# A change to a kernel

A Trainium2 kernel in raw Bass. Each change is traced through the code before it is run; then its result is given, and at the end why.

## The reference

~~~python
import numpy as np
import jax
import jax.numpy as jnp
def _softmax(x, axis=-1):
    return jax.nn.softmax(x, axis=axis)
def _gelu(x):
    return jax.nn.gelu(x, approximate=True)
def _silu(x):
    return jax.nn.silu(x)
def _sigmoid(x):
    return jax.nn.sigmoid(x)
def _layernorm(x, axis=-1, eps=1e-05):
    m = jnp.mean(x, axis=axis, keepdims=True)
    v = jnp.var(x, axis=axis, keepdims=True)
    return (x - m) / jnp.sqrt(v + eps)
def _scatter_add(tgt, idx, src, axis=0):
    return tgt.at[idx].add(src)
def _segment_sum(src, seg, n):
    return jax.ops.segment_sum(src, seg, n)
kernel_name = 'mk_gnn_resnorm_d1_gnn_r8_1e75c5'
def setup_inputs(seed: int=0):
    np.random.seed(seed)
    _w = jnp.asarray
    def _rec_inputs():
        import jax
        import jax.numpy as jnp
        _gk = jax.random.key(seed)
        x = -0.000202 + 1 * jax.random.normal(jax.random.fold_in(_gk, 1), (6250, 128), jnp.float32)
        _s = jax.random.randint(jax.random.fold_in(_gk, 2), (50000,), 0, 6250, jnp.int32)
        _d = jax.random.randint(jax.random.fold_in(_gk, 3), (50000,), 0, 6250, jnp.int32)
        _loop = jnp.arange(6250, dtype=jnp.int32)
        src = jnp.concatenate([_s, _d, _loop])
        dst = jnp.concatenate([_d, _s, _loop])
        _o = jnp.argsort(dst, stable=True)
        src = src[_o]
        dst = dst[_o]
        edge_attr_128 = -4.21973e-05 + 0.999841 * jax.random.normal(jax.random.fold_in(_gk, 11), (106250, 128), jnp.float32)
        return (x, src, dst, edge_attr_128)
    x, src, dst, edge_attr_128 = _rec_inputs()
    def _L0_gnn_setup():
        import jax, jax.numpy as jnp
        import numpy as np
        N_NODES = 6250
        N_EDGES = 75000
        F = 128
        LOG2 = np.float32(np.log(2.0))
        def shifted_softplus(x):
            return jax.nn.softplus(x) - LOG2
        key = jax.random.key(seed)
        k1, k2, k3, k4, k5 = jax.random.split(key, 5)
        nodes = jax.random.normal(k1, (N_NODES, F), dtype=jnp.float32)
        edges = jax.random.normal(k2, (N_EDGES, F), dtype=jnp.float32)
        edge_index = jax.random.randint(k3, (2, N_EDGES), 0, N_NODES, dtype=jnp.int32)
        W1 = jax.random.normal(k4, (F, F), dtype=jnp.float32) * np.float32(1.0 / np.sqrt(F))
        W2 = jax.random.normal(k5, (F, F), dtype=jnp.float32) * np.float32(1.0 / np.sqrt(F))
        b1 = jnp.zeros((F,), dtype=jnp.float32)
        b2 = jnp.zeros((F,), dtype=jnp.float32)
        return {'nodes': nodes, 'edges': edges, 'edge_index': edge_index, 'W1': W1, 'b1': b1, 'W2': W2, 'b2': b2}
    _L0_gnn_all = _L0_gnn_setup()
    _L0_gnn_in = {k: v for k, v in _L0_gnn_all.items() if k in ('W1', 'b1', 'W2', 'b2')}
    del _L0_gnn_all
    return {'x': x, 'src': src, 'dst': dst, 'edge_attr_128': edge_attr_128, 'L0_gnn_W1': _L0_gnn_in['W1'], 'L0_gnn_b1': _L0_gnn_in['b1'], 'L0_gnn_W2': _L0_gnn_in['W2'], 'L0_gnn_b2': _L0_gnn_in['b2']}
def reference(x, src, dst, edge_attr_128, L0_gnn_W1, L0_gnn_b1, L0_gnn_W2, L0_gnn_b2):
    import jax
    import jax.numpy as jnp
    def _L0_gnn_ref(nodes, edges, edge_index, W1, b1, W2, b2):
        import jax, jax.numpy as jnp
        import numpy as np
        N_NODES = 6250
        N_EDGES = 75000
        F = 128
        LOG2 = np.float32(np.log(2.0))
        def shifted_softplus(x):
            return jax.nn.softplus(x) - LOG2
        x = shifted_softplus(edges @ W1 + b1)
        x = x @ W2 + b2
        receiver = edge_index[0]
        sender = edge_index[1]
        msg = nodes[sender] * x
        out = jax.ops.segment_sum(msg, receiver, num_segments=nodes.shape[0])
        return out
    edge_index = jnp.stack([src, dst])
    x = _layernorm(x + _L0_gnn_ref(x, edge_attr_128, edge_index, L0_gnn_W1, L0_gnn_b1, L0_gnn_W2, L0_gnn_b2), axis=-1)
    return x
_drawn_inputs = setup_inputs
def setup_inputs(seed=0):
    import zlib
    import numpy as np
    out = dict(_drawn_inputs(seed))
    spreads = {'L0_gnn_b1': (0.0, 0.1), 'L0_gnn_b2': (0.0, 0.1)}
    factors = {}
    for name, (base, spread) in spreads.items():
        noise = np.random.default_rng([zlib.crc32(name.encode()), seed]).standard_normal(out[name].shape)
        drawn = base * np.exp(spread * noise) if base else spread * noise
        out[name] = jnp.asarray(drawn.astype(out[name].dtype))
    for name, factor in factors.items():
        out[name] = (out[name] * factor).astype(out[name].dtype)
    return out
~~~

## The kernel

This version passes the check below. Parts that the changes do not touch are left out, as marked.

~~~python
import math
from contextlib import ExitStack
from itertools import groupby
import numpy as np
import concourse.bass as bass
from concourse import mybir
P = 128
TILES = 4
GROUP = P * TILES
DEPTH = 4
ROUND = 4
COLS = ROUND * TILES
LN2 = math.log(2.0)
EPS = 1e-5
SPLITS = 3
BLOCKS = 49
KINDS = BLOCKS + 1
WIDTH = P + 4
CHUNKS = (52, 52, 52, 36, 16)
SIGMAS = 5.5
DRIFT = 60
FILL_ROWS = 12
ENGINES = 16
BUFFERS = 2
ITEM_TILES = 6
ITEM_BLOCKS = 4
REGIONS = 4
HOTS = 4
def gnn_program(nc, x, src, dst, edge, w1, b1, w2, b2, out):
    fp32, bf16 = mybir.dt.float32, mybir.dt.bfloat16
    i32, u16, u8 = mybir.dt.int32, mybir.dt.uint16, mybir.dt.uint8
    ALU, ACT, AX = mybir.AluOpType, mybir.ActivationFunctionType, mybir.AxisListType
    nodes, feat = x.shape
    edges = edge.shape[0]
    assert feat == P and -(-nodes // P) == BLOCKS
    groups = -(-edges // GROUP)
    whole = edges // GROUP
    assert groups == whole + 1 and sum(CHUNKS) == groups
    last_start = edges - GROUP
    repeated = whole * GROUP - last_start
    max_base = nodes - P
    late_groups = groups - P
    tail = nodes - P * (BLOCKS - 1)
    rounds = groups // ROUND
    chunk_n = len(CHUNKS)
    max_cols = max(CHUNKS) * TILES
    max_rounds = max(CHUNKS) // ROUND
    def first_group(c):
        return sum(CHUNKS[:c])
    def chunk_of(g):
        return next(c for c in range(chunk_n) if g < first_group(c + 1))
    def loops(c, b, margin):
        n0, n1 = (first_group(h) * GROUP * nodes / edges for h in (c, c + 1))
        low = max(b * P, n0 - margin if c else 0)
        return max(0, min((b + 1) * P, nodes, n1 + margin) - low)
    def share(c, b):
        n = CHUNKS[c] * GROUP - (repeated if c == chunk_n - 1 else 0)
        return n * (edges - nodes) / edges * min(P, nodes - b * P) / nodes
    def tiles_of(c, b):
        if b == BLOCKS:
            return 2 if c == chunk_n - 1 else 0
        mean = share(c, 0)
        most = mean + SIGMAS * math.sqrt(mean) + loops(c, min(b, BLOCKS - 2), DRIFT)
        return math.ceil(most / P)
    def cap(c, b):
        return P * tiles_of(c, b)
    def least(c, b):
        mean = share(c, b)
        low = max(0, mean - SIGMAS * math.sqrt(mean) + loops(c, b, -DRIFT))
        return cap(c, b) - math.ceil((cap(c, b) - low) / FILL_ROWS) * FILL_ROWS
    def extra(c):
        n = [tiles_of(c, b) for b in range(BLOCKS)]
        more = [b for b in range(BLOCKS) if n[b] > min(n)]
        assert max(n) == min(n) + 1 and more == list(range(more[0], more[0] + len(more)))
        return min(n), more[0], len(more)
    def rows_of(c):
        return sum(cap(c, b) for b in range(KINDS))
    buffer_rows = max(rows_of(c) for c in range(chunk_n))
    def chunk_row(c):
        return c % BUFFERS * buffer_rows
    def block_row(c, b):
        return chunk_row(c) + sum(cap(c, a) for a in range(b))
    sorted_rows = BUFFERS * buffer_rows + max(CHUNKS) * GROUP
    items = []
    for c in range(chunk_n):
        for k, same in groupby(range(BLOCKS), lambda b: tiles_of(c, b)):
            same = list(same)
            n = min(ITEM_TILES // k, ITEM_BLOCKS)
            items += [(c, b, min(n, same[-1] + 1 - b), k) for b in same[::n]]
    first_item = [next(i for i, item in enumerate(items) if item[0] == c) for c in range(chunk_n)]
    first_item.append(len(items))
    ctx = ExitStack()
    with ctx:
        def sb(name, shape, dtype):
            return ctx.enter_context(nc.sbuf_tensor(name, shape, dtype))
        def bank(name):
            return ctx.enter_context(nc.psum_tensor(name, [P, GROUP], fp32))
        def sem(name):
            return ctx.enter_context(nc.semaphore(name))
        def sems(name, n):
            return [sem(f"{name}{k}") for k in range(n)]
        messages = nc.dram_tensor("messages", (sorted_rows, WIDTH), fp32, kind="Internal").ap()
        dst_ids = nc.dram_tensor("dst_ids", (groups, GROUP), u8, kind="Internal").ap()
        dst_full = nc.dram_tensor("dst_full", (groups, GROUP), u16, kind="Internal").ap()
        src_ids = nc.dram_tensor("src_ids", (groups, GROUP), u16, kind="Internal").ap()
        spare = -(-(BLOCKS * P + 1 + P - nodes) // FILL_ROWS)
        table_rows = nodes + spare * FILL_ROWS
        table = nc.dram_tensor("table", (table_rows, feat), fp32, kind="Internal").ap()
        ident = sb("ident", [P, P], fp32)
        lower = sb("lower", [P, P], fp32)
        strict = sb("strict", [P, P], bf16)
        ones = sb("ones", [P, P], bf16)
        ones_f = sb("ones_f", [P, P], fp32)
        one = sb("one", [P, 1], fp32)
        eps = sb("eps", [P, 1], fp32)
        lane = sb("lane", [P, 1], fp32)
        lane_row = sb("lane_row", [P, chunk_n * P], fp32)
        kind_row = sb("kind_row", [P, KINDS], bf16)
        zeros = sb("zeros", [P, FILL_ROWS * WIDTH], fp32)
        w1_sb = sb("w1_sb", [P, P], fp32)
        w2_sb = sb("w2_sb", [P, P], fp32)
        b1_col = sb("b1_col", [P, 1], fp32)
        b1_neg = sb("b1_neg", [P, 1], fp32)
        b1_rows = sb("b1_rows", [P, P], fp32)
        b2_bc = sb("b2_bc", [P, P], fp32)
        b2_part = sb("b2_part", [P, SPLITS, P], bf16)
        b2_rest = sb("b2_rest", [P, SPLITS, P], fp32)
        b2_sum = sb("b2_sum", [P, 2, P], bf16)
        b2_rows = sb("b2_rows", [P, TILES, P], bf16)
        id_n = (P, late_groups)
        id_in = [sb(f"id_in{k}", [n, 2, GROUP], i32) for k, n in enumerate(id_n)]
        id_out = [sb(f"id_out{k}", [n, GROUP], u8) for k, n in enumerate(id_n)]
        src_f = [sb(f"src_f{k}", [n, GROUP], fp32) for k, n in enumerate(id_n)]
        repeated_ids = sb("repeated_ids", [1, repeated], i32)
        lo = sb("lo", [P, 2], fp32)
        hi = sb("hi", [P, 2], fp32)
        base_f = sb("base_f", [P, 2], fp32)
        base_diag = sb("base_diag", [P, groups], fp32)
        span = sb("span", [P, 2], fp32)
        outside = sb("outside", [P, 2], fp32)
        outside_any = sb("outside_any", [P, 1], fp32)
        base_row = sb("base_row", [1, groups], i32)
        over = sb("over", [1, chunk_n, 2 * BLOCKS], fp32)
        most_row = sb("most_row", [1, chunk_n, BLOCKS], fp32)
        least_row = sb("least_row", [1, BUFFERS, BLOCKS], fp32)
        over_any = sb("over_any", [1, 1], fp32)
        flag = sb("flag", [1, 1], i32)
        node_i = sb("node_i", [P, groups * TILES], i32)
        block_of = sb("block_of", [P, groups * TILES], bf16)
        lane_of = sb("lane_of", [P, groups * TILES], fp32)
        kind_hot = sb("kind_hot", [P, 2, max_cols * KINDS], bf16)
        by8 = sb("by8", [P, max_rounds, 8, KINDS], bf16)
        counts = sb("counts", [P, 2, max_rounds, KINDS], bf16)
        counts_so_far = sb("counts_so_far", [P, 2, max_rounds, KINDS], bf16)
        equal = sb("equal", [P, 2, max_rounds, COLS], bf16)
        earlier = sb("earlier", [P, max_rounds, COLS], bf16)
        offset = sb("offset", [P, 2, max_cols], fp32)
        chosen = sb("chosen", [P, COLS, KINDS], fp32)
        rank_sum = sb("rank_sum", [P, 2, COLS], fp32)
        row_idx = sb("row_idx", [P, groups * TILES], i32)
        edge_sb = sb("edge_sb", [P, DEPTH, TILES, feat], fp32)
        edge_t = sb("edge_t", [P, 2, GROUP], fp32)
# ... lines 163 to 232 left out
        x_summed = sem("x_summed")
        x_dst_ready = sem("x_dst_ready")
        w_ready = sem("w_ready")
        msg_ready = sem("msg_ready")
        lane_put = sem("lane_put")
        scattered = sems("scattered", DEPTH)
        region_in = sems("region_in", REGIONS)
        hot_ready = sem("hot_ready")
        y_summed = sem("y_summed")
        y_added = sem("y_added")
        stats_ready = sem("stats_ready")
        mean_var_ready = sem("mean_var_ready")
        std_ready = sem("std_ready")
        rstd_ready = sem("rstd_ready")
        shift_ready = sem("shift_ready")
        norm_ready = sem("norm_ready")
        out_saved = sem("out_saved")
        flag_ready = sem("flag_ready")
        g_arrived = sem("g_arrived")
        g_table_set = sem("g_table_set")
        g_ids_ready = sem("g_ids_ready")
        g_ids_saved = sem("g_ids_saved")
        g_edge_in = sem("g_edge_in")
        g_rows_in = sem("g_rows_in")
        g_cols_in = sem("g_cols_in")
        g_idx_ready = sem("g_idx_ready")
        g_gathered = sem("g_gathered")
        g_gathers_started = sem("g_gathers_started")
        g_adds_started = sem("g_adds_started")
        g_transposed = sem("g_transposed")
        g_edge_t = sem("g_edge_t")
        g_h = sem("g_h")
        g_abs = sem("g_abs")
        g_exp = sem("g_exp")
        g_log = sem("g_log")
        g_soft = sem("g_soft")
        g_w = sem("g_w")
        g_msg = sem("g_msg")
        g_src_col = sem("g_src_col")
        g_same = sem("g_same")
        g_to_trash = sem("g_to_trash")
        g_add_idx = sem("g_add_idx")
        g_comb = sem("g_comb")
        g_summed = sem("g_summed")
        g_added = sem("g_added")
        g_y_in = sem("g_y_in")
        g_stats = sem("g_stats")
        g_mean_var = sem("g_mean_var")
        g_std = sem("g_std")
        g_rstd = sem("g_rstd")
        g_shift = sem("g_shift")
        g_norm = sem("g_norm")
        g_out_saved = sem("g_out_saved")
        block = ctx.enter_context(nc.Block())
        steps = groups + 4
        loop_items = first_item[chunk_n - 1]
        item_step = []
        for c in range(chunk_n - 1):
            n = first_item[c + 1] - first_item[c]
            begin = first_group(c + 1) + 8
            stretch = CHUNKS[c + 1] - (9 if c < chunk_n - 2 else 2)
            item_step += [begin + i * stretch // n for i in range(n)]
        items_at = {s: [i for i in range(loop_items) if item_step[i] == s]
                    for s in range(steps + 8)}
        assert all(sum(items[i][2] for i in mine) <= ITEM_BLOCKS and len(mine) <= min(HOTS, REGIONS)
                   for mine in items_at.values())
        last_step = max(steps, max(item_step) + 2)
        last_n = items[-1][2]
        out_stores = len(items) - loop_items + (last_n > 1)
        def slot(g):
            return g % DEPTH, g // DEPTH
        def scattered_by(g):
            return [16 * TILES * ((g - b) // DEPTH + 1) for b in range(DEPTH)]
        def columns(c):
            return slice(first_group(c) * TILES, first_group(c + 1) * TILES)
        def hot_view(c):
            n = CHUNKS[c] * TILES
            return kind_hot[:, c % 2, 0:KINDS * n].rearrange("p (n b) -> p n b", b=KINDS)
        def out_views(b0, n):
            return out[b0 * P:(b0 + n) * P, :].rearrange("(b l) f -> l b f", l=P)
        def fills(c, rows_at_once):
            found = []
            for (low, high), same in groupby(range(BLOCKS), lambda b: (least(c, b), cap(c, b))):
                same = list(same)
                for b in same[::ENGINES]:
                    n = min(ENGINES, same[-1] + 1 - b)
                    place = messages[block_row(c, b):block_row(c, b + n), :].rearrange(
                        "(b r) w -> b r w", b=n)
                    step = rows_at_once if n > 1 else high - low
                    for r0 in range(low, high, step):
                        r1 = min(high, r0 + step)
                        found.append((
                            place[:, r0:r1, :].rearrange("b (m r) w -> b m (r w)", r=FILL_ROWS),
                            zeros[0:n, :].unsqueeze(1).broadcast_to(
                                [n, (r1 - r0) // FILL_ROWS, FILL_ROWS * WIDTH])))
            r0, r1 = chunk_row(c) + rows_of(c), chunk_row(c) + buffer_rows
            if r1 > r0:
                r = (r1 - r0) // 32
                assert r <= FILL_ROWS
                found.append((messages[r0:r1, :].rearrange("(p r) w -> p (r w)", p=32),
                              zeros[0:32, 0:r * WIDTH]))
            return found
        fills_of = [fills(c, FILL_ROWS * (4 if c else 100)) for c in range(BUFFERS)]
        def lane_parts(k):
            j0, j1 = k * P * TILES, (k * P + id_n[k]) * TILES
            both = [(c, slice(max(j0, columns(c).start), min(j1, columns(c).stop))) for c in range(chunk_n)]
            return [(c, part) for c, part in both if part.start < part.stop]
        def region_view(i):
            c, b, n, k = items[i]
            return messages[block_row(c, b):block_row(c, b + n), :].rearrange(
                "(b p k) w -> p b (k w)", b=n, p=P)
        def region_tile(i):
            c, b, n, k = items[i]
            return region[:, i % REGIONS, 0:n * k, :].rearrange("p (b k) w -> p b (k w)", b=n)
        def last_bank(i):
            return (ps_y, ps_t, ps_h[0], ps_h[1])[(i - loop_items) % 4]
        def counted_at(c):
            return first_group(c) // ROUND + 2
        def ranks_until(r):
            return r + sum(counted_at(c) < r for c in range(chunk_n))
        PIECES = 8
        piece_at = {}
        for c in range(chunk_n - 1):
            every = max(1, (CHUNKS[c] - 12) // PIECES)
            for j in range(PIECES):
                piece_at[first_group(c) + 4 + j * every] = (c + 1, j)
        @block.sync
        def _(sp):
            ids = (dst, src)
            def load_ids(k, j, arrived):
                if k == 0:
                    sp.dma_start(id_in[0][:, j, :], ids[j][0:P * GROUP].rearrange("(p e) -> p e", p=P)
                                 ).then_inc(arrived, 16)
                    return
                for p0, n in ((0, 64), (64, late_groups - 65)):
                    e0 = (P + p0) * GROUP
                    sp.dma_start(id_in[1][p0:p0 + n, j, :],
                                 ids[j][e0:e0 + n * GROUP].rearrange("(p e) -> p e", p=n)
                                 ).then_inc(arrived, 16)
                last = id_in[1][late_groups - 1:late_groups, j, :]
                if j == 0:
                    sp.dma_start(last, dst[last_start:edges].rearrange("(p e) -> p e", p=1)
                                 ).then_inc(arrived, 16)
                else:
                    sp.wait_ge(repeated_set, 1)
                    sp.dma_start(last[:, 0:repeated], repeated_ids[:, :]).then_inc(arrived, 16)
                    sp.dma_start(last[:, repeated:GROUP],
                                 src[last_start + repeated:edges].rearrange("(p e) -> p e", p=1)
                                 ).then_inc(arrived, 16)
            def save_ids(k):
                sp.wait_ge(ids_ready, k + 1)
                sp.dma_start(dst_ids[k * P:k * P + id_n[k], :], id_out[k][:, :]).then_inc(ids_saved, 16)
            def load_edges(g):
                b, rnd = slot(g)
                if g >= DEPTH:
                    sp.wait_ge(transposed, g - DEPTH + 1)
                start = last_start if g == whole else g * GROUP
                sp.dma_start(edge_sb[:, b, :, :].rearrange("p q f -> p (q f)"),
                             edge[start:start + GROUP, :].rearrange("(p q) f -> p (q f)", q=TILES)
                             ).then_inc(edge_in[b], 16)
            def load_rows(g):
                b, rnd = slot(g)
                if g >= DEPTH:
                    sp.wait_ge(onehot_ready, g - DEPTH + 1)
                if g in (0, P):
                    sp.wait_ge(ids_saved, 16 * (g // P + 1))
                sp.dma_start(id_rows[:, b, :],
                             dst_ids[g:g + 1, :].broadcast_to([P, GROUP])).then_inc(rows_in[b], 16)
            def load_window(g):
                b, rnd = slot(g)
                if g in (0, P):
                    sp.wait_ge(base_ready, g // P + 1)
                base = sp.value_load(base_row[0:1, g:g + 1], min_val=0, max_val=max_base)
                if g >= DEPTH:
                    sp.wait_ge(x_summed, g - DEPTH + 1)
                sp.dma_start(window_x[:, b, :], x[bass.ds(base, P), :]).then_inc(window_in[b], 16)
            def load_region(i):
                c = items[i][0]
                if i == first_item[c]:
                    for d, n in enumerate(scattered_by(first_group(c + 1) - 1)):
                        sp.wait_ge(scattered[d], n)
                if i >= REGIONS:
                    sp.wait_ge(y_summed, i - REGIONS + 1)
                sp.dma_start(region_tile(i), region_view(i)).then_inc(region_in[i % REGIONS], 16)
            load_ids(0, 0, dst_in[0])
            load_ids(0, 1, src_in[0])
            sp.dma_start(w1_sb[:, :], w1).then_inc(weights_in, 16)
            load_edges(0)
            load_edges(1)
            sp.dma_start(b1_col[:, :], b1.rearrange("(p o) -> p o", o=1)).then_inc(weights_in, 16)
            sp.dma_start(w2_sb[:, :], w2).then_inc(weights_in, 16)
# ... lines 424 to 436 left out
            for s in range(last_step):
# ... lines 438 to 452 left out
                if s >= 4 and todo:
                    c, place, zero = todo.pop(0)
                    sp.dma_start(place, zero).then_inc(prefilled[c], 16)
            assert not todo
            for i in range(loop_items, len(items)):
# ... lines 458 to 480 left out
            def general_path():
                sp.drain().then_inc(g_arrived, 1)
                sp.wait_ge(g_arrived, 5)
                sp.dma_start(table[0:nodes, :].rearrange("(p r) f -> p (r f)", p=125),
                             x.rearrange("(p r) f -> p (r f)", p=125)).then_inc(g_table_set, 16)
                sp.dma_start(table[nodes:table_rows, :].rearrange("(p r) f -> p (r f)", r=FILL_ROWS),
                             zeros[0:spare, 0:FILL_ROWS * feat]).then_inc(g_table_set, 16)
                sp.wait_ge(g_ids_saved, 64)
                general(0)
# ... lines 490 to 505 left out
        def _(pool):
            pool.memset(repeated_ids[:, :], BLOCKS * P).then_inc(repeated_set, 1)
            pool.memset(zeros[:, :], 0.0).then_inc(zeros_set, 1)
            pool.wait_ge(zeros_set, 1)
            for place, zero in fills_of[0]:
                pool.dma_start(place, zero).then_inc(prefilled[0], 16)
            pool.memset(ident[:, :], 0.0).then_inc(pool_const, 1)
            pool.memset(lower[:, :], 1.0).then_inc(pool_const, 1)
            pool.memset(strict[:, :], 1.0).then_inc(pool_const, 1)
            pool.iota(lane[:, :], pattern=[[0, 1]], base=0, channel_multiplier=1,
                      allow_small_or_imprecise_dtypes=True).then_inc(pool_const, 1)
            pool.iota(kind_row[:, :], pattern=[[1, KINDS]], base=0, channel_multiplier=0,
                      allow_small_or_imprecise_dtypes=True).then_inc(pool_const, 1)
            pool.iota(lane_row[:, :], pattern=[[1, chunk_n * P]], base=0, channel_multiplier=0,
# ... lines 520 to 529 left out
            for g in range(groups):
# ... lines 531 to 542 left out
                for q in range(TILES):
                    j = g * TILES + q
                    pool.indirect_dma_start(
                        out=messages,
                        out_offset=bass.IndirectOffsetOnAxis(ap=row_idx[:, j:j + 1], axis=0),
                        in_=msg[:, b, q, :], in_offset=None).then_inc(scattered[b], 16)
# ... lines 549 to 566 left out
            def general_path():
                pool.drain().then_inc(g_arrived, 1)
                pool.wait_ge(g_arrived, 5)
                pool.wait_ge(g_table_set, 32)
                general(0)
                with pool.Fori(1, whole) as g:
                    general(g)
                general(whole)
# ... lines 575 to 580 left out
            def convert_src(k):
                act.wait_ge(src_in[k], (16, 64)[k])
                nc.scalar.activation(src_f[k][:, :], id_in[k][:, 1, :], ACT.Copy
                                     ).then_inc(src_ready, 1)
            convert_src(0)
            def copy_edge_t(g):
                act.wait_ge(transposed, g + 1)
                if g >= 2:
                    act.wait_ge(h_ready, g - 1)
                nc.scalar.activation(edge_t[:, g % 2, :], ps_t[:, :], ACT.Copy).then_inc(edge_t_ready, 1)
# ... lines 591 to 603 left out
            def copy_x_dst(g):
                act.wait_ge(x_summed, g + 1)
                if g >= 2:
                    act.wait_ge(msg_ready, g - 1)
                nc.scalar.activation(x_dst[:, g % 2, :], ps_x[:, :], ACT.Copy).then_inc(x_dst_ready, 1)
            def put_lanes(g):
                b, rnd = slot(g)
                if g == 0:
                    act.wait_ge(lanes_ready, len(lane_parts(0)))
                if g == P:
                    act.wait_ge(lanes_ready, len(lane_parts(0)) + len(lane_parts(1)))
                if g >= DEPTH:
                    act.wait_ge(scattered[b], 16 * TILES * rnd)
                nc.scalar.activation(msg[:, b, :, P:P + 1],
                                     lane_of[:, g * TILES:(g + 1) * TILES].unsqueeze(2), ACT.Copy
                                     ).then_inc(lane_put, 1)
# ... lines 620 to 639 left out
            def general(g):
                act.wait_ge(g_transposed, g + 1)
                nc.scalar.activation(edge_t[:, 0, :], ps_t[:, :], ACT.Copy).then_inc(g_edge_t, 1)
                act.wait_ge(g_h, g + 1)
                part = softlog[:, 0, :]
                nc.scalar.activation(part, ps_h[0][:, :], ACT.Abs, bias=b1_col[:, 0:1]).then_inc(g_abs, 1)
                act.wait_ge(g_abs, g + 1)
                nc.scalar.activation(part, part, ACT.Exp, scale=-1.0).then_inc(g_exp, 1)
                act.wait_ge(g_exp, g + 1)
                nc.scalar.activation(part, part, ACT.Ln, bias=one[:, 0:1]).then_inc(g_log, 1)
                act.wait_ge(g_comb, g + 1)
                nc.scalar.activation(soft[:, 1, :], ps_x[:, :], ACT.Copy).then_inc(g_summed, 1)
# ... lines 652 to 675 left out
        def _(dve):
            done = [0]
            def then(ins):
                done[0] += 1
                ins.then_inc(prep, 1)
                dve.wait_ge(prep, done[0])
# ... lines 682 to 690 left out
            dve.wait_ge(dve_const, 9)
            for row, of, n_chunks in ((most_row, cap, chunk_n), (least_row, least, BUFFERS)):
                for c in range(n_chunks):
                    for n, same in groupby(range(BLOCKS), lambda b: of(c, b)):
                        same = list(same)
                        done[0] += 1
                        nc.vector.memset(row[:, c, same[0]:same[-1] + 1], float(n)).then_inc(prep, 1)
            def find_base(k):
                n, g0 = id_n[k], k * P
                dve.wait_ge(dst_in[k], (16, 48)[k])
                then(nc.vector.tensor_reduce(lo[0:n, k:k + 1], id_in[k][:, 0, :], AX.X, ALU.min))
                then(nc.vector.tensor_reduce(hi[0:n, k:k + 1], id_in[k][:, 0, :], AX.X, ALU.max))
                then(nc.vector.tensor_scalar(base_f[:, k:k + 1], lo[:, k:k + 1], float(max_base), None,
                                             ALU.min))
                if k == 0:
                    dve.wait_ge(pool_const, 9)
                nc.vector.tensor_scalar(base_diag[0:n, g0:g0 + n], ident[0:n, 0:n],
                                        base_f[0:n, k:k + 1], None, ALU.mult).then_inc(diag_ready, 1)
                nc.vector.tensor_scalar(id_out[k][:, :], id_in[k][:, 0, :], base_f[0:n, k:k + 1], 255.0,
                                        ALU.subtract, ALU.min).then_inc(ids_ready, 1)
                dve.wait_ge(base_sum, k + 1)
                into = (ps_x, ps_y)[k]
                nc.vector.tensor_copy(base_row[:, g0:g0 + n], into[0:1, 0:n]).then_inc(base_ready, 1)
            def find_outside():
                then(nc.vector.tensor_tensor(span[:, :], hi[:, :], base_f[:, :], ALU.subtract))
                then(nc.vector.tensor_scalar(outside[:, :], span[:, :], float(P - 1), None, ALU.is_gt))
                nc.vector.tensor_reduce(outside_any[:, :], outside[:, :], AX.X, ALU.max
                                        ).then_inc(outside_ready, 1)
            def turn_src(k):
                n = id_n[k]
                cols = slice(k * P * TILES, (k * P + n) * TILES)
                dve.wait_ge(src_turned, k + 1)
                turned = (ps_w[0], ps_y)[k][:, :].rearrange("p (q g) -> p g q", q=TILES)[:, 0:n, :]
                then(nc.vector.tensor_copy(
                    node_i[:, cols].rearrange("p (g q) -> p g q", q=TILES), turned))
                then(nc.vector.tensor_scalar(row_idx[:, cols], node_i[:, cols], 7, None,
                                             ALU.arith_shift_right))
                then(nc.vector.tensor_copy(block_of[:, cols], row_idx[:, cols]))
                then(nc.vector.tensor_scalar(node_i[:, cols], node_i[:, cols], P - 1, None,
                                             ALU.bitwise_and))
                for c, part in lane_parts(k):
                    nc.vector.tensor_scalar(lane_of[:, part], node_i[:, part], float(c * P), None, ALU.add
                                            ).then_inc(lanes_ready, 1)
            def prepare(c, j):
                n = CHUNKS[c] * TILES
                r = n // COLS
                hots, kinds = hot_view(c), block_of[:, columns(c)]
                if j < 4:
                    j0, j1 = j * n // 4, (j + 1) * n // 4
                    nc.vector.tensor_tensor(
                        hots[:, j0:j1, :], kinds[:, j0:j1].unsqueeze(2).broadcast_to([P, j1 - j0, KINDS]),
                        kind_row[:, :].unsqueeze(1).broadcast_to([P, j1 - j0, KINDS]), ALU.is_equal
                    ).then_inc(prep, 1)
                    done[0] += 1
                elif j == 4:
                    dve.wait_ge(prep, done[0])
                    rows = hots.rearrange("p (r c) b -> p r c b", c=COLS)
                    part = by8[:, 0:r, :, :]
                    then(nc.vector.tensor_tensor(part, rows[:, :, 0:8, :], rows[:, :, 8:16, :], ALU.add))
                    then(nc.vector.tensor_tensor(part[:, :, 0:4, :], part[:, :, 0:4, :],
                                                 part[:, :, 4:8, :], ALU.add))
                    then(nc.vector.tensor_tensor(part[:, :, 0:2, :], part[:, :, 0:2, :],
                                                 part[:, :, 2:4, :], ALU.add))
                    then(nc.vector.tensor_tensor(counts[:, c % 2, 0:r, :], part[:, :, 0, :],
                                                 part[:, :, 1, :], ALU.add))
                elif j == 5:
                    then(nc.vector.memset(counts_so_far[:, c % 2, 0, :], 0.0))
                    for k in range(1, r):
                        then(nc.vector.tensor_tensor(
                            counts_so_far[:, c % 2, k, :], counts_so_far[:, c % 2, k - 1, :],
                            counts[:, c % 2, k - 1, :], ALU.add))
                else:
                    by_round = kinds.rearrange("p (r c) -> p r c", c=COLS)
                    if j == 6:
                        then(nc.vector.memset(earlier[:, 0:r, :], 0.0))
                    for d in (range(1, 8) if j == 6 else range(8, COLS)):
                        same = equal[:, d % 2, 0:r, d:COLS]
                        then(nc.vector.tensor_tensor(same, by_round[:, :, d:COLS],
                                                     by_round[:, :, 0:COLS - d], ALU.is_equal))
                        then(nc.vector.tensor_tensor(earlier[:, 0:r, d:COLS], earlier[:, 0:r, d:COLS],
                                                     same, ALU.add))
                    if j == 7:
                        k, b0, m = extra(c)
                        into = offset[:, c % 2, 0:n]
                        then(nc.vector.tensor_scalar(into, kinds, float(b0), 0.0, ALU.subtract, ALU.max))
                        then(nc.vector.tensor_scalar(into, into, float(m), float(P), ALU.min, ALU.mult))
                        then(nc.vector.tensor_tensor(into, into, earlier[:, 0:r, :].rearrange(
                            "p r c -> p (r c)"), ALU.add))
                        nc.vector.scalar_tensor_tensor(into, kinds, float(P * k), into,
                                                       ALU.mult, ALU.add).then_inc(chunk_ready, 1)
                        dve.wait_ge(chunk_ready, c + 1)
            def choose(r):
                c = chunk_of(r * ROUND)
                k = r - first_group(c) // ROUND
                dve.wait_ge(rank_ready, ranks_until(r) + 1)
                hots = hot_view(c)[:, k * COLS:(k + 1) * COLS, :]
                nc.vector.tensor_tensor(
                    chosen[:, :, :], ps_r[:, 0:KINDS].unsqueeze(1).broadcast_to([P, COLS, KINDS]),
                    hots, ALU.mult).then_inc(rank_taken, 1)
            def sum_chosen(r):
                c = chunk_of(r * ROUND)
                dve.wait_ge(rank_taken, ranks_until(r) + 1)
                nc.vector.tensor_reduce(rank_sum[:, r % 2, :], chosen[:, :, :], AX.X, ALU.add
                                        ).then_inc(rank_summed, 1)
            def place(r):
                c = chunk_of(r * ROUND)
                k = r - first_group(c) // ROUND
                dve.wait_ge(rank_summed, r + 1)
                nc.vector.scalar_tensor_tensor(
                    row_idx[:, r * COLS:(r + 1) * COLS], rank_sum[:, r % 2, :], float(chunk_row(c)),
                    offset[:, c % 2, k * COLS:(k + 1) * COLS], ALU.add, ALU.add
                ).then_inc(row_idx_ready, 1)
            def check_counts(c):
                dve.wait_ge(rank_ready, ranks_until(counted_at(c)) + 2)
                total = ps_r[0:1, 0:BLOCKS]
                if c < BUFFERS:
                    then(nc.vector.tensor_tensor(over[:, c, BLOCKS:2 * BLOCKS], total,
                                                 least_row[:, c, :], ALU.is_lt))
                nc.vector.tensor_tensor(over[:, c, 0:BLOCKS], total, most_row[:, c, :], ALU.is_gt
                                        ).then_inc(rank_taken, 1)
            find_base(0)
            turn_src(0)
            def make_bias():
                dve.wait_ge(weights_in, 64)
                then(nc.vector.tensor_scalar(b1_neg[:, :], b1_col[:, :], -1.0, None, ALU.mult))
                nc.vector.tensor_scalar(b1_rows[:, :], ones_f[:, :], b1_col[:, 0:1], -LN2,
                                        ALU.mult, ALU.add).then_inc(b1_ready, 1)
                dve.wait_ge(b2_shift, 1)
                then(nc.vector.tensor_tensor(b2_bc[:, :], ps_w[1][:, 0:P], b2_bc[:, :], ALU.add))
                rest = b2_bc[:, :]
                for k in range(SPLITS):
                    then(nc.vector.tensor_copy(b2_part[:, k, :], rest))
                    then(nc.vector.tensor_tensor(b2_rest[:, k, :], rest, b2_part[:, k, :], ALU.subtract))
                    rest = b2_rest[:, k, :]
                then(nc.vector.tensor_scalar(b2_sum[:, 0, :], b2_part[:, 0, :], ident[:, 0:1], None,
                                             ALU.mult))
                then(nc.vector.scalar_tensor_tensor(b2_sum[:, 1, :], b2_part[:, 1, :], ident[:, 1:2],
                                                    b2_sum[:, 0, :], ALU.mult, ALU.add))
                for q in range(TILES):
                    nc.vector.scalar_tensor_tensor(b2_rows[:, q, :], b2_part[:, 2, :],
                                                   ident[:, 2:3], b2_sum[:, 1, :],
                                                   ALU.mult, ALU.add).then_inc(b2_ready, 1)
            def make_onehot(g):
                b, rnd = slot(g)
                dve.wait_ge(rows_in[b], 16 * (rnd + 1))
                if g >= 2:
                    dve.wait_ge(x_summed, g - 1)
                nc.vector.tensor_scalar(onehot[:, g % 2, :], id_rows[:, b, :], lane[:, 0:1],
                                        None, ALU.is_equal).then_inc(onehot_ready, 1)
            def softplus(g):
                dve.wait_ge(log_ready, g + 1)
                if g >= 2:
                    dve.wait_ge(w_ready, g - 1)
                nc.vector.scalar_tensor_tensor(soft[:, g % 2, :], ps_h[g % 2][:, :], b1_neg[:, 0:1],
                                               softlog[:, g % 2, :], ALU.max, ALU.add
                                               ).then_inc(soft_ready, 1)
            def multiply(g):
                b, rnd = slot(g)
                dve.wait_ge(w_ready, g + 1)
                dve.wait_ge(x_dst_ready, g + 1)
                if g >= DEPTH:
                    dve.wait_ge(scattered[b], 16 * TILES * rnd)
                nc.vector.tensor_tensor(msg[:, b, :, 0:P],
                                        ps_w[g % 2][:, :].rearrange("p (q f) -> p q f", q=TILES),
                                        x_dst[:, g % 2, :].rearrange("p (q f) -> p q f", q=TILES),
                                        ALU.mult).then_inc(msg_ready, 1)
            def make_hot(i):
                c, _, n, k = items[i]
                dve.wait_ge(region_in[i % REGIONS], 16 * (i // REGIONS + 1))
                if i >= HOTS:
                    dve.wait_ge(y_summed, i - HOTS + 1)
                lanes = lane_row[:, c * P:(c + 1) * P].unsqueeze(1).broadcast_to([P, n * k, P])
                nc.vector.tensor_tensor(
                    hot[:, i % HOTS, 0:n * k, :], lanes,
                    region[:, i % REGIONS, 0:n * k, P:P + 1].broadcast_to([P, n * k, P]), ALU.is_equal
                ).then_inc(hot_ready, 1)
            def add_y(mine, sums):
                c, b = items[mine[0]][0:2]
                n = sum(items[i][2] for i in mine)
                if mine[0] == 0:
                    dve.wait_ge(x_in, 32)
                if c:
                    dve.wait_ge(y_added, first_item[c])
                dve.wait_ge(y_summed, mine[-1] + 1)
                rows = y_sb[:, b:b + n, :].rearrange("p b f -> p (b f)")
                nc.vector.tensor_tensor(rows, sums[:, 0:n * feat], rows, ALU.add
                                        ).then_inc(y_added, len(mine))
# ... lines 878 to 881 left out
            sum_chosen(0)
            place(0)
            for s in range(last_step):
                g = s - 3
# ... lines 886 to 896 left out
                if s < groups and s % ROUND == 3 and r < rounds:
                    place(r)
                if s < groups and s % ROUND == 3 and r == counted_at(chunk_of(s)):
                    check_counts(chunk_of(s))
# ... lines 901 to 910 left out
            def statistics(i):
                _, b, n, _ = items[i]
                add_y([i], last_bank(i))
                dve.wait_ge(y_added, i + 1)
                for a in range(b, b + n):
                    nc.vector.bn_stats(stats[:, a, :], y_sb[:, a, :]).then_inc(stats_ready, 1)
            def aggregate(i):
                _, b, n, _ = items[i]
                dve.wait_ge(stats_ready, b + n)
                for a in range(b, b + n):
                    nc.vector.bn_aggr(mean_var[:, a, :], stats[:, a, :]).then_inc(mean_var_ready, 1)
            def scales(i):
                _, b, n, _ = items[i]
                dve.wait_ge(std_ready, b + n)
                nc.vector.reciprocal(rstd[:, b:b + n], std[:, b:b + n]).then_inc(rstd_ready, n)
                dve.wait_ge(rstd_ready, b + n)
                nc.vector.scalar_tensor_tensor(shift[:, b:b + n], mean_var[:, b:b + n, 0], -1.0,
                                               rstd[:, b:b + n], ALU.mult, ALU.mult
                                               ).then_inc(shift_ready, n)
# ... lines 930 to 969 left out
            def general_path():
                nc.vector.drain().then_inc(g_arrived, 1)
                dve.wait_ge(g_arrived, 5)
                then(nc.vector.tensor_scalar(trash_col[:, :], lane[:, :], float(BLOCKS * P + 1), None,
                                             ALU.add))
                general(0)
# ... lines 976 to 994 left out
        def _(pe):
            def sum_base(k):
                n, g0 = id_n[k], k * P
                pe.wait_ge(diag_ready, k + 1)
                into = (ps_x, ps_y)[k]
                nc.tensor.matmul(into[:, 0:n], ones_f[0:n, :], base_diag[0:n, g0:g0 + n],
                                 start=True, stop=True).then_inc(base_sum, 1)
            def turn_src(k):
                n = id_n[k]
                into = (ps_w[0], ps_y)[k]
                pe.wait_ge(src_ready, k + 1)
                if k == 1:
                    pe.wait_ge(base_ready, 2)
                for q in range(TILES):
                    last = nc.tensor.transpose(into[:, q * P:q * P + n], src_f[k][:, q::TILES],
                                               ident[0:n, 0:n])
                last.then_inc(src_turned, 1)
            def transpose(g):
                b, rnd = slot(g)
                pe.wait_ge(edge_in[b], 16 * (rnd + 1))
                if g >= 1:
                    pe.wait_ge(edge_t_ready, g)
                for q in range(TILES):
                    last = nc.tensor.transpose(ps_t[:, q * P:(q + 1) * P], edge_sb[:, b, q, :],
                                               ident[:, :])
                last.then_inc(transposed, 1)
            def layer1(g):
                pe.wait_ge(edge_t_ready, g + 1)
                if g >= 2:
                    pe.wait_ge(soft_ready, g - 1)
                nc.tensor.matmul(ps_h[g % 2][:, :], w1_sb[:, :], edge_t[:, g % 2, :],
                                 start=True, stop=True).then_inc(h_ready, 1)
            def sum_x(g):
                b, rnd = slot(g)
                pe.wait_ge(window_in[b], 16 * (rnd + 1))
                pe.wait_ge(onehot_ready, g + 1)
                if g >= 1:
                    pe.wait_ge(x_dst_ready, g)
                for q in range(TILES):
                    last = nc.tensor.matmul(ps_x[:, q * P:(q + 1) * P], onehot[:, g % 2, q::TILES],
                                            window_x[:, b, :], start=True, stop=True)
                last.then_inc(x_summed, 1)
# ... lines 1037 to 1050 left out
            def rank(r):
                c = chunk_of(r * ROUND)
                k = r - first_group(c) // ROUND
                if k == 0:
                    pe.wait_ge(chunk_ready, c + 1)
                if r:
                    pe.wait_ge(rank_taken, ranks_until(r))
                nc.tensor.matmul(ps_r[:, 0:KINDS], strict[:, :], counts[:, c % 2, k, :],
                                 start=True, stop=False)
                nc.tensor.matmul(ps_r[:, 0:KINDS], ones[:, :], counts_so_far[:, c % 2, k, :],
                                 start=False, stop=True).then_inc(rank_ready, 1)
            def count_chunk(c):
                k = CHUNKS[c] // ROUND - 1
                pe.wait_ge(rank_taken, ranks_until(counted_at(c)) + 1)
                nc.tensor.matmul(ps_r[:, 0:KINDS], ones[:, :], counts[:, c % 2, k, :],
                                 start=True, stop=False)
                nc.tensor.matmul(ps_r[:, 0:KINDS], ones[:, :], counts_so_far[:, c % 2, k, :],
                                 start=False, stop=True).then_inc(rank_ready, 1)
            def sum_block(i, into):
                _, _, n, tiles = items[i]
                pe.wait_ge(hot_ready, i + 1)
                for a in range(n):
                    for k in range(tiles):
                        last = nc.tensor.matmul(into[:, a * feat:(a + 1) * feat],
                                                hot[:, i % HOTS, a * tiles + k, :],
                                                region[:, i % REGIONS, a * tiles + k, 0:feat],
                                                start=(k == 0), stop=(k == tiles - 1))
                last.then_inc(y_summed, 1)
            def sum_blocks(mine):
                if mine and mine[0]:
                    pe.wait_ge(y_added, mine[0])
                a = 0
                for i in mine:
                    n = items[i][2]
                    sum_block(i, ps_y[:, a * feat:(a + n) * feat])
                    a += n
            def sum_last(i):
                if i == loop_items:
                    pe.wait_ge(edge_t_ready, groups)
                    pe.wait_ge(soft_ready, groups)
                pe.wait_ge(y_added, max(loop_items, i - 3))
                sum_block(i, last_bank(i)[:, :])
# ... lines 1093 to 1149 left out
            def general_path():
                pe.drain().then_inc(g_arrived, 1)
                pe.wait_ge(g_arrived, 5)
                general(0)
                with pe.Fori(1, whole) as g:
                    general(g)
                general(whole)
# ... lines 1157 to 1159 left out
_INPUTS = ["x", "src", "dst", "edge_attr_128", "L0_gnn_W1", "L0_gnn_b1", "L0_gnn_W2", "L0_gnn_b2"]
def kernel(**inputs):
# ... lines 1162 to 1165 left out
    for name in _INPUTS:
        a = np.ascontiguousarray(inputs[name])
        arrays[f"in_{name}"] = a
        views.append(nc.dram_tensor(f"in_{name}", a.shape, mybir.dt.from_np(a.dtype),
                                    kind="ExternalInput").ap())
    shape = np.asarray(inputs["x"]).shape
    views.append(nc.dram_tensor("out", shape, mybir.dt.float32, kind="ExternalOutput").ap())
    gnn_program(nc, *views)
    return run_bass_kernel_spmd(nc, [arrays], core_ids=[0]).results[0]["out"]
~~~

## The check

Each version is built for the chip and then run in the instruction-level simulator with its race detector on. The run must end, and the outputs must be finite and agree with the reference within bounds. A version can fail by a data race, a semaphore race, a deadlock, NaN or inf, wrong values, a read of memory that it has not written, or a refusal by the build. The simulator fills memory that was never written with NaN and refuses most reads of bytes that still belong to an earlier tile.

## Change 1, to the kernel above

~~~diff
--- before.py
+++ after.py
@@ -20,6 +20,7 @@
 SIGMAS = 5.5
 DRIFT = 60
 FILL_ROWS = 12
+GAP = 2
 ENGINES = 16
 BUFFERS = 2
 ITEM_TILES = 6
@@ -67,19 +68,20 @@
     def least(c, b):
         mean = share(c, b)
         low = max(0, mean - SIGMAS * math.sqrt(mean) + loops(c, b, -DRIFT))
-        return cap(c, b) - math.ceil((cap(c, b) - low) / FILL_ROWS) * FILL_ROWS
+        high = cap(c, b) + GAP
+        return high - math.ceil((high - low) / FILL_ROWS) * FILL_ROWS
     def extra(c):
         n = [tiles_of(c, b) for b in range(BLOCKS)]
         more = [b for b in range(BLOCKS) if n[b] > min(n)]
         assert max(n) == min(n) + 1 and more == list(range(more[0], more[0] + len(more)))
         return min(n), more[0], len(more)
     def rows_of(c):
-        return sum(cap(c, b) for b in range(KINDS))
+        return sum(cap(c, b) + GAP for b in range(KINDS))
     buffer_rows = max(rows_of(c) for c in range(chunk_n))
     def chunk_row(c):
         return c % BUFFERS * buffer_rows
     def block_row(c, b):
-        return chunk_row(c) + sum(cap(c, a) for a in range(b))
+        return chunk_row(c) + sum(cap(c, a) + GAP for a in range(b))
     sorted_rows = BUFFERS * buffer_rows + max(CHUNKS) * GROUP
     items = []
     for c in range(chunk_n):
@@ -310,14 +312,16 @@
             return kind_hot[:, c % 2, 0:KINDS * n].rearrange("p (n b) -> p n b", b=KINDS)
         def out_views(b0, n):
             return out[b0 * P:(b0 + n) * P, :].rearrange("(b l) f -> l b f", l=P)
+        def places(c, b, n):
+            return messages[block_row(c, b):block_row(c, b + n), :].rearrange(
+                "(b r) w -> b r w", b=n)
         def fills(c, rows_at_once):
             found = []
-            for (low, high), same in groupby(range(BLOCKS), lambda b: (least(c, b), cap(c, b))):
+            for (low, high), same in groupby(range(BLOCKS), lambda b: (least(c, b), cap(c, b) + GAP)):
                 same = list(same)
                 for b in same[::ENGINES]:
                     n = min(ENGINES, same[-1] + 1 - b)
-                    place = messages[block_row(c, b):block_row(c, b + n), :].rearrange(
-                        "(b r) w -> b r w", b=n)
+                    place = places(c, b, n)
                     step = rows_at_once if n > 1 else high - low
                     for r0 in range(low, high, step):
                         r1 = min(high, r0 + step)
@@ -339,8 +343,7 @@
             return [(c, part) for c, part in both if part.start < part.stop]
         def region_view(i):
             c, b, n, k = items[i]
-            return messages[block_row(c, b):block_row(c, b + n), :].rearrange(
-                "(b p k) w -> p b (k w)", b=n, p=P)
+            return places(c, b, n)[:, 0:cap(c, b), :].rearrange("b (p k) w -> p b (k w)", p=P)
         def region_tile(i):
             c, b, n, k = items[i]
             return region[:, i % REGIONS, 0:n * k, :].rearrange("p (b k) w -> p b (k w)", b=n)
@@ -776,7 +779,7 @@
                         then(nc.vector.tensor_scalar(into, into, float(m), float(P), ALU.min, ALU.mult))
                         then(nc.vector.tensor_tensor(into, into, earlier[:, 0:r, :].rearrange(
                             "p r c -> p (r c)"), ALU.add))
-                        nc.vector.scalar_tensor_tensor(into, kinds, float(P * k), into,
+                        nc.vector.scalar_tensor_tensor(into, kinds, float(P * k + GAP), into,
                                                        ALU.mult, ALU.add).then_inc(chunk_ready, 1)
                         dve.wait_ge(chunk_ready, c + 1)
             def choose(r):
~~~

### Trace

1. Hunks in order.
   - `GAP = 2`: a new module constant.
   - `least`, `rows_of` and `block_row`: every kind 0..49 of a chunk now takes `cap + 2` rows of DRAM `messages`. `least_row` and `buffer_rows` follow.
   - `places`: a new view helper. `fills` now uses it with the upper end `cap + GAP`.
   - `region_view`: takes only rows `0:cap` of each block for the load into `region`.
   - `prepare`, j == 7: the multiplier in `offset` becomes `P * k + GAP`, which flows into `row_idx`.
   - No semaphore, PSUM bank or SBUF shape changes.

2. Sizes of the chunks. A 52-group chunk has 26624 edges, so `share(c, 0)` = 26624 × 0.941176 × 0.02048 ≈ 513.2, and 5.5σ ≈ 124.6. The sum 637.8 gives 5 tiles, or 6 where loops add more than about 2.2.
   - Chunk 0 (nodes 0..1566, margin 60, top 1626): blocks 0..12 have 6 tiles, 13 blocks.
   - Chunk 1 (1506..3192): blocks 11..24, 14 blocks.
   - Chunk 2 (3072.2..4758.4): blocks 24..37, 14 blocks.
   - Chunk 3: base 4 tiles, blocks 36..45 get 5.
   - Chunk 4: base 2 tiles, blocks 44..48 get 3, and kind 49 gets 2.

   Cap sums are 33024, 33152, 33152, 26368 and 13440. Each gains 50 × 2 = 100, so `buffer_rows` = 33252.

3. Does the scatter address agree with `block_row`? `row_idx` is `rank_sum + chunk_row + offset`, with `offset` = `kinds * (P*k + GAP) + P * clamp(kinds - b0, 0, m) + earlier`. For chunk 0, kind 20: 20 × 642 + 13 × 128 = 14504, and `block_row(0, 20)` = 13 × 770 + 7 × 642 = 14504. Kind 49 of chunk 4 gives 49 × 258 + 5 × 128, which is also the sum of the caps plus 98. All values are far below 2^24, where the Trainium skill's VectorE page says fp32 arithmetic stays exact on integers. The address is right.

4. Does `least` stay non-negative and divisible? With cap 768 and low 516.6, high is 770, 253.4/12 rounds up to 22, and least is 770 − 264 = 506. With cap 640, high is 642 and least is 378. Block 48 has low 425 − 113.4 = 311.6, so 642 − 336 = 306. Each span is a multiple of 12, as `"b (m r) w -> b m (r w)"` needs, and `least` only drops, so the `is_lt` test does not become stricter.

5. Does `assert not todo` still hold? For chunk 1 the batched groups are 0..10, 13..23, and 25..47 in two batches. Each takes ceil(264/48) = 6 pieces, as ceil(252/48) did. Blocks 11, 12, 24 and 48 are singles, one piece each. That makes 28 pieces in both versions, so the schedule that consumes them is not lengthened.

6. Is the tail fill legal? In `fills`, `r0 = chunk_row(c) + rows_of(c)`. For c = 0 it covers 33124..33251, which is 128 rows, so r = 4 with 32 partitions. That is within `FILL_ROWS`. For c = 1 nothing is left. The shapes fit.

7. `region_view`: `places(c, b, n)` splits n × (cap + 2) rows evenly, because an item groups blocks of one tile count. The slice `0:cap` then splits as p = 128 and k tiles with k·132 contiguous, matching `region_tile`. Reads therefore skip the current chunk's own gap rows.

8. Who writes each row of buffer 0 before chunk 2 reads it? Chunk 2 uses buffer 0 (2 % 2) but has its own layout. Only `fills_of` for c in 0 and 1 exist, so buffer 0 has the zeros of layout 0 plus what chunks 0 and 2 scatter.
   - In layout 0, `for (low, high), same in groupby(range(BLOCKS), ...)` covers kinds 0..48 up to cap + GAP.
   - Kind 49 is not in `range(BLOCKS)`. Its cap is 0 for chunk 0, but `rows_of` now gives it 2 rows.
   - Those rows start at `block_row(0, 49)` = 33024 + 98 = 33122, so they are 33122 and 33123. The tail fill begins at 33124.

   Before the change kind 49 had no rows in chunk 0, so the block fills and the tail fill met without a hole.

9. Can anything else write rows 33122 and 33123? Chunk 0 has no kind 49: `repeated_ids` set to `BLOCKS * P` enters only the last group. Chunk 0's kind 48 is bounded by its cap and ends below 33120. The remaining writer is chunk 2.

10. Does chunk 2 read them? `block_row(2, 48)` = 48 × 642 + 14 × 128 = 32608. Block 48 has 5 tiles, so `region_view` reads 32608..33247. The hole is local row 514 and 515: 514 = 5 × 102 + 4 is partition 102, slot 4, and 515 is partition 103, slot 0. Does chunk 2 write rank 514? Block 48 holds 106 nodes, with mean 425 and σ about 20.6, and no loops from chunk 2. Reaching 515 edges is more than 4σ away. The rows stay unwritten.

11. What do those rows do? `load_region` brings NaN into `region`, both the 128 features and the lane column. `make_hot` compares lanes with NaN by `is_equal` and gives 0 for that row. In `sum_block`, `nc.tensor.matmul(into[...], hot[...], region[..., 0:feat])` multiplies 0 by NaN and sums over partitions, so NaN spreads over all 128 lanes of block 48. `add_y` puts it in `y_sb`, and the layer norm carries it to the last 106 rows of `out`. Lane mismatch is enough for stale finite rows, but not for NaN.

12. Other holes. In buffer 1, layout 1's kind-49 gap is relative rows 33250 and 33251. Chunk 3 reads below 26468, so it does not touch them. Chunk 4 reads buffer 0 only up to 13540, including gap rows of layout 0 that were filled up to `cap + GAP`. Chunk 0 and chunk 1 read only their own caps, filled from `least`. The pieces left out around `todo` take `c, place, zero` entries; no printed fill covers the two rows.

13. Ordering: the scatter and load waits (`scattered`, `prefilled`, `y_summed`) are unchanged, and `region_in` still counts one DMA per item. No new race arises from the address shift, since distinct buffers stay disjoint at `chunk_row` multiples of 33252.

14. Weighing: the two rows 33122 and 33123 of `messages` are read without a write on every schedule. The memory is NaN-filled, so the forecast is NaN from the block-48 sum of chunk 2. The same event could be reported as an unwritten read, but the NaN is the mechanism that the fill makes visible.

Verdict before the run: it produces NaN or inf (chance of passing: 6 in 100).

### Result

The version produced NaN or inf.

~~~text
NonfiniteError: messages has 264 nan elements, 0.3125%
~~~

## Trying a fix

Steps 8 to 11 found this. The 264 nan elements are 2 rows of `WIDTH` = 132, rows 33122 and 33123; 0.3125% makes the read 84480 elements, or 640 rows, block 48's five tiles in chunk 2. `rows_of` must not give kind 49 a gap that no fill covers.

~~~diff
--- before.py
+++ after.py
@@ -77,5 +77,5 @@
         return min(n), more[0], len(more)
     def rows_of(c):
-        return sum(cap(c, b) + GAP for b in range(KINDS))
+        return sum(cap(c, b) for b in range(KINDS)) + GAP * BLOCKS
     buffer_rows = max(rows_of(c) for c in range(chunk_n))
     def chunk_row(c):
~~~

`rows_of(0)` becomes 33122, where block 48's fill ends, and `buffer_rows` 33250, so the tail fill covers 128 rows and still splits over 32 partitions. Chunk 1 then ends exactly at its buffer's end. Kind 49's address in chunk 4 and the number of fills stay. The risk left is chunks 3 and 4, which the first run may not have reached, and the left-out lines; their printed addresses recount well. Chance of passing: 91 in 100.

The patched version passed the check.

The pass confirms that block 48's load in chunk 2 no longer meets unwritten rows, and that chunks 3 and 4 and the left-out lines brought no further failure in the check; the patched version was not run on a chip. The patch cures the fault and adds no ordering. It gives up only the gap after kind 49, behind which no block follows. No printed line needs the same repair.

## Why change 1 failed

The deciding rule belongs to the check: the simulator fills memory that was never written with NaN, and here the read of `messages` met it. Before the change, kind 49 took `cap` rows, none in chunk 0, so the block fills met the tail fill without a hole, and chunk 2 found either zeros or chunk 0's rows there.

A chip would read whatever those DRAM rows hold: NaN or inf would spoil block 48 through `sum_block`, finite rows without a lane match would not.

The trace in hindsight. The forecast was right. Step 8 decided it, with step 10 supplying the read.

Step 4 is false in "`least` only drops": for block 48 of chunks 0 and 1 it rises from 304 to 306, and it rises by the same 2 in blocks 11 and 12 of chunk 0 (480 to 482 and 384 to 386) and in blocks 11, 12 and 24 of chunk 1. So the `is_lt` test does become stricter there, by two edges. All of these stay at or below their `low` (311.6 for block 48, 388.6 for chunk 0's block 12), so the step's other sums stand, and the patched version, which leaves `least` alone, passed.

Step 14 is false in "NaN from the block-48 sum": the message finds the NaN already in `messages`. Step 11's spread through the matmul was therefore not shown by the run.

Steps 5 and 13 lean partly on left-out lines, the building of `todo` and the `prefilled` waits.

To carry over. When padding is added per block in a reused, prefilled buffer, check that each row a later chunk reads is filled or written before that read. Where the layout loops over more blocks than the fill, as `range(KINDS)` does over `range(BLOCKS)`, count the rows that the extra blocks take, and follow any unfilled row into the layout of the next chunk that uses the buffer.
